# A change to a kernel

A Trainium2 kernel in raw Bass. Each change is traced through the code before it is run; then its result is given, and at the end why.

## The inputs

From the reference program:

~~~python
kernel_name = 'mk_adj_resnorm_d4_adj_r2_f84c0d'
~~~

The reference program's inputs, by name, type and shape:

~~~text
x: float32 [4096, 128]
adj: float32 [4096, 4096]
L0_gnn_w_global: float32 [1]
L0_gnn_w_local: float32 [4096]
L0_gnn_W_agg: float32 [128, 128]
L1_gnn_H_v: float32 [128, 1]
L2_gnn_W1: float32 [128, 16]
L2_gnn_W2: float32 [16, 128, 128]
L2_gnn_b: float32 [16, 128]
L3_gnn_W: float32 [128, 128]
L3_gnn_b: float32 [128]
~~~

## The kernel

This version passes the check below. Parts that the changes do not touch are left out, as marked.

~~~python
from contextlib import ExitStack
import concourse.bass as bass
from concourse import mybir
F32 = mybir.dt.float32
F32R = mybir.dt.float32r
BF16 = mybir.dt.bfloat16
ALU = mybir.AluOpType
ACT = mybir.ActivationFunctionType
P = 128
N = 4096
D = 128
TILES = N // P
GT = 4
GN = GT * P
GROUPS = N // GN
# ... lines 16 to 21 stand in the diff
BIG = 2.0 ** 80
def build(nc, x, adj_rows, adj_cols, w_global, w_local, w_agg, h_v, w1, w2, b2, w3t, b3, out):
    with ExitStack() as ctx:
        def sb(name, shape, dt=F32):
            return ctx.enter_context(nc.sbuf_tensor(name, shape, dt))
        def sem(name):
            return ctx.enter_context(nc.semaphore(name))
        KB = 1024
        arena = nc.sbuf_usable_end // 32 * 32 - 176 * KB
        def place(name, at_kb, shape, dt=F32):
            return nc.alloc_sbuf_tensor_at(name, shape, dt, offset=arena + at_kb * KB)
        XA = place("XA", 0, [P, TILES * D])
        XB = place("XB", 16, [P, TILES * D])
        SG = place("SG", 32, [P, TILES * D])
        h_hi = place("h_hi", 16, [P, TILES * D], F32R)
# ... lines 37 to 44 stand in the diff
        s_hi = place("s_hi", 144, [P, TILES * D], F32R)
        s_lo = place("s_lo", 160, [P, TILES * D], F32R)
        w2_sb = sb("w2_sb", [P, K * D])
        penalty = w2_sb[:, :].bitcast(BF16)
        acc_sb = sb("acc_sb", [P, 4, GN])
# ... lines 50 to 57 stand in the diff
        w1_sb = sb("w1_sb", [D, K])
        w1_hi = sb("w1_hi", [D, K], F32R)
        w1_lo = sb("w1_lo", [D, K], F32R)
        b2_sb = sb("b2_sb", [K, D])
        b3_sb = sb("b3_sb", [1, D])
        ones_row = sb("ones_row", [1, P])
        hv_sb = sb("hv_sb", [D, 1])
        hv_wide = sb("hv_wide", [D, P])
        gate = sb("gate", [P, TILES + 1])
        gate4 = sb("gate4", [P, GT])
        stats = sb("stats", [P, GT, 6])
        mv = sb("mv", [P, GT, 2])
        var4 = sb("var4", [P, GT])
        rstd = sb("rstd", [P, GT])
        minus_half = sb("minus_half", [P, GT])
        row_max = sb("row_max", [P, GT])
        neg_max = sb("neg_max", [P, GT])
        row_sum = sb("row_sum", [P, GT])
        has_edge = sb("has_edge", [P, GT])
        inv_sum = sb("inv_sum", [P, GT])
        node_all = sb("node_all", [P, TILES * K])
        node_cur = sb("node_cur", [P, K])
        node4 = sb("node4", [P, GT * K])
        nodeT_sb = sb("nodeT_sb", [K, GN])
        acc = ctx.enter_context(nc.psum_tensor("acc", [P, 4, GN], F32))
# ... lines 83 to 89 stand in the diff
        w2_landed = sem("w2_landed")
# ... lines 91 to 97 stand in the diff
        consts = sem("consts")
        gate_exp = sem("gate_exp")
        gate_step = sem("gate_step")
        hv_ready = sem("hv_ready")
        w1_hi_done = sem("w1_hi_done")
        w1_cut = sem("w1_cut")
        acc_saved = sem("acc_saved")
        nat_done = sem("nat_done")
        nat_read = sem("nat_read")
# ... lines 107 to 134 left out
        p_hi = sem("p_hi")
        p_lo = sem("p_lo")
        p_node = sem("p_node")
        p_node_saved = sem("p_node_saved")
        p_hw = sem("p_hw")
        p_hw_read = sem("p_hw_read")
        mix_done = sem("mix_done")
        mix_hi = sem("mix_hi")
        mix_lo = sem("mix_lo")
# ... lines 144 to 151 stand in the diff
            return cols(buf, t * D, D)
        def group(buf, g):
            return cols(buf, g * GN, GN)
        def bank_of(b):
            return acc[:, b, :] if isinstance(b, int) else acc[:, bass.ds(b, 1), :].rearrange("p o n -> p (o n)")
        def pair(r):
            return ring[:, 2 * r:2 * r + 2, :].rearrange("p a n -> p (a n)")
        block = ctx.enter_context(nc.Block())
        @block.sync
        def _(sp):
            def load(c, src, n, after=None, value=None):
                if after is not None:
                    sp.wait_ge(after, value)
                sp.dma_start(ring[:, c, :].rearrange("p (a n) -> p a n", a=src.shape[1]), src).then_inc(landed[c], 16)
            def columns(g, c):
                if isinstance(g, int):
                    return adj_cols[g:g + 1, :, c * SLOT:(c + 1) * SLOT].rearrange("o p n -> p o n")
                return adj_cols[bass.ds(g, 1), :, c * SLOT:(c + 1) * SLOT].rearrange("o p n -> p o n")
            def wide(t):
                part = slice(t * GN, (t + 1) * GN) if isinstance(t, int) else bass.ds(t * GN, GN)
                return adj_cols[0:4, :, part].rearrange("g p n -> p g n")
            def rows(t, half):
                return adj_rows[bass.ds(t, 1), :, half * SLOT:(half + 1) * SLOT].rearrange("o p n -> p o n")
            for c in range(CHUNKS):
                sp.dma_start(group(XA, c), group(x, c)).then_inc(x_landed[c], 16)
# ... lines 177 to 185 stand in the diff
            sp.wait_ge(max_done, TILES)
            sp.dma_start(w2_sb[:, :], w2).then_inc(w2_landed, 16)
            for c in range(CHUNKS):
# ... lines 189 to 206 stand in the diff
                             group(XA, g).rearrange("p (t d) -> p t d", d=D)).then_inc(stored, 16)
            sp.wait_ge(stored, 16 * GROUPS)
        @block.gpsimd
        def _(pool):
            pool.memset(ident[:, :], 0.0).then_inc(ident_zero, 1)
            pool.memset(minus_half[:, :], -0.5).then_inc(consts, 1)
            pool.memset(ones_row[:, :], 1.0).then_inc(consts, 1)
# ... lines 214 to 217 left out
            with pool.Fori(0, 4 * GROUPS) as e:
                pool.wait_ge(var_done, e + 1)
                pool.tensor_tensor(rstd[:, :], var4[:, :], minus_half[:, :], ALU.pow).then_inc(rstd_done, 1)
        @block.scalar
        def _(act):
            for dst, src in ((wagg_sb[:, :], w_agg), (gate[:, 0:TILES], w_local), (gate[:, TILES:TILES + 1], w_global),
# ... lines 224 to 234 stand in the diff
                    act.wait_ge(nat_done, turned_back)
                act.activation(acc_sb[:, k, :], bank, ACT.Copy).then_inc(acc_saved, 1)
            def keep_xn(e, dst):
                act.wait_ge(x_done, e + 1)
                act.activation(dst, xn[:, :, :].rearrange("p t d -> p (t d)"), ACT.Copy).then_inc(xn_kept, 1)
            def save_xT(n, first=False):
                act.wait_ge(xT_done, n + 1)
                if not first:
                    act.wait_ge(small_done, n)
                act.activation(xT_sb[:, :], xT[:, :], ACT.Copy).then_inc(xT_saved, 1)
            def save_scores(g):
                act.wait_ge(small_done, g + 1)
                act.activation(group(SG, g), turn[:, 0, :], ACT.Copy, scale=1.0 / BIG).then_inc(small_saved, 1)
# ... lines 248 to 263 stand in the diff
                    if c == 6:
                        keep_xn(g - 1, group(XB, g - 1))
                    if c == 7:
                        save_xT(g - 1, first=first)
            layer0(1)
# ... lines 269 to 275 stand in the diff
            keep_xn(last, group(XB, last))
            def exponential(g, r, first=False):
                act.wait_ge(negmax_done, g * GT + (r + 1))
                if r == 0 and not first:
                    act.wait_ge(inv_done, g)
                act.activation(pair(r), pair(r), ACT.Exp, bias=neg_max[:, r:r + 1], scale=BIG,
                               accum_out=row_sum[:, r:r + 1]).then_inc(exp_done, 1)
            def evict(g, r):
                for c in range(CHUNKS):
                    act.wait_ge(turned, g * (GT * CHUNKS) + (r * CHUNKS + c + 1))
                    act.activation(eT[:, r // 2, 4 * c:4 * c + 4, (r % 2) * P:(r % 2 + 1) * P],
                                   turn[:, c % 2, :].rearrange("p (a n) -> p a n", a=4), ACT.Copy).then_inc(evicted, 1)
            def layer1(g, first=False, last=False):
                for r in range(GT):
                    if r < GT - 1:
                        exponential(g, r + 1)
                    elif not last:
                        exponential(g + 1, 0)
                    evict(g, r)
                    if r == 1 and not first:
                        save_acc(weighed, g * 2, bank_of((g + 3) % 4), turned_back=g + (GROUPS - 1))
            exponential(0, 0, first=True)
            layer1(0, first=True)
            with act.Fori(1, GROUPS - 1) as g:
                layer1(g)
            layer1(GROUPS - 1, last=True)
# ... lines 302 to 320 stand in the diff
                    act.wait_ge(nodeT_done, g)
                act.activation(node4[:, :], cols(node_all, g * (GT * K), GT * K), ACT.Copy).then_inc(node4_done, 1)
            def node_turned(g):
                act.wait_ge(nodeT_done, g + 1)
                act.wait_ge(nat_done, g + 2 * GROUPS)
                act.activation(nodeT_sb[:, :], xT[0:K, :], ACT.Copy).then_inc(nodeT_saved, 1)
            def h_high(g):
                act.wait_ge(small_done, g + (GROUPS + 1))
                act.activation(group(h_hi, g), turn[:, 0, :], ACT.Copy).then_inc(small_saved, 1)
# ... lines 330 to 341 stand in the diff
                    if c == 6:
                        keep_xn(g - 4 + 2 * GROUPS, group(XA, g - 4))
                    if c == 7:
                        save_xT(g - 4 + GROUPS)
            act.wait_ge(mix_done, TILES)
            layer2(4)
            with act.Fori(5, GROUPS) as g:
# ... lines 349 to 360 stand in the diff
                if t % 4 == 1:
                    node_turned(k)
                if t % 4 == 3:
                    keep_xn(k + 2 * GROUPS, group(XA, k))
                    save_xT(k + GROUPS)
# ... lines 366 to 383 stand in the diff
            def three(dst, x_hi, x_lo, m_hi, m_lo, start, stop):
                pe.matmul(dst, x_hi, m_hi, start=start, stop=False)
# ... lines 386 to 397 stand in the diff
                    pe.wait_ge(nat_read, e)
                for q in range(GT):
                    mm = pe.matmul(nat[:, q * D:(q + 1) * D], acc_sb[:, k, q * P:(q + 1) * P], weight[:, :],
                                   start=True, stop=not extra)
                    if extra:
                        mm = pe.matmul(nat[:, q * D:(q + 1) * D], nodeT_sb[:, q * P:(q + 1) * P], b2_sb[:, :],
                                       start=False, stop=True)
                mm.then_inc(nat_done, 1)
            def turn_x(e):
                pe.wait_ge(x_done, e + 1)
                for q in range(GT):
                    mm = pe.transpose(xT[:, q * P:(q + 1) * P], xn[:, q, :], ident[:, :])
                mm.then_inc(xT_done, 1)
            def scores(g):
                pe.wait_ge(xT_saved, g + 1)
                if not (isinstance(g, int) and g == 0):
                    pe.wait_ge(small_saved, g)
# ... lines 415 to 428 stand in the diff
                        turn_x(g - 1)
                    if c == 7:
                        scores(g - 1)
            layer0(1, four_ago=False)
            with pe.Fori(2, 4) as g:
                layer0(g, four_ago=False)
            with pe.Fori(4, GROUPS) as g:
# ... lines 436 to 440 left out
            def turn_rows(g, r, c):
                if c == 0:
                    pe.wait_ge(exp_done, g * GT + (r + 1))
                if not (isinstance(g, int) and g == 0 and r == 0 and c < 2):
                    pe.wait_ge(evicted, g * (GT * CHUNKS) + (r * CHUNKS + c - 1))
                for a in range(4):
                    mm = pe.transpose(turn[:, c % 2, a * P:(a + 1) * P],
                                      pair(r)[:, (4 * c + a) * P:(4 * c + a + 1) * P], ident[:, :])
                mm.then_inc(turned, 1)
            def weigh(g, half, ts, bank):
                for t in ts:
                    if t == 0 and half == 0:
                        pe.wait_ge(acc_saved, g + (GROUPS - 3))
                    if t % 4 == 0:
                        pe.wait_ge(evicted, g * (GT * CHUNKS) + ((2 * half + 1) * CHUNKS + t // 4 + 1))
                    mm = pe.matmul(bank[:, half * PN:(half + 1) * PN], tile(XB, t), eT[:, half, t, :],
                                   start=(t == 0), stop=(t == TILES - 1))
                    if t == TILES - 1:
                        mm.then_inc(weighed, 1)
            def layer1(g, first=False):
                for r in range(GT):
                    for c in range(CHUNKS):
                        turn_rows(g, r, c)
                        ts = range((r % 2) * 16 + 2 * c, (r % 2) * 16 + 2 * c + 2)
                        if r < 2 and not first:
                            weigh(g - 1, 1, ts, bank_of((g + 3) % 4))
                        if r >= 2:
                            weigh(g, 0, ts, bank_of(g % 4))
                    if r == 2 and not first:
                        turn_back(g + (GROUPS - 1), 0, ident)
            pe.wait_ge(xn_kept, GROUPS)
            layer1(0, first=True)
            with pe.Fori(1, GROUPS) as g:
                layer1(g)
            def turn_tile(t):
                if t >= TILES - GT:
                    pe.wait_ge(x_done, 2 * GROUPS)
                elif t == 0:
                    pe.wait_ge(x_done, 2 * GROUPS - 2)
                elif t == TILES - 2 * GT:
                    pe.wait_ge(x_done, 2 * GROUPS - 1)
                if t >= 1:
                    pe.wait_ge(p_lo, t)
                pe.transpose(xT[:, 0:P], tile(XA, t), ident[:, :]).then_inc(p_xT, 1)
            def node(t):
# ... lines 486 to 521 stand in the diff
                        bases(t + 2, k)
            def turn_node(g):
                pe.wait_ge(node4_done, g + 1)
                pe.wait_ge(xT_saved, g + GROUPS)
                for q in range(GT):
                    mm = pe.transpose(xT[0:K, q * P:(q + 1) * P], node4[:, q * K:(q + 1) * K], ident[:, :])
                mm.then_inc(nodeT_done, 1)
            def project(g):
                pe.wait_ge(xT_saved, g + (GROUPS + 1))
                pe.wait_ge(small_saved, g + GROUPS)
                if not (isinstance(g, int) and g == 0):
                    pe.wait_ge(h_lo_done, g)
                for q in range(GT):
                    pe.matmul(turn[:, 0, q * D:(q + 1) * D], xT_sb[:, q * P:(q + 1) * P], w3t_sb[:, :],
                              start=True, stop=False)
                    mm = pe.matmul(turn[:, 0, q * D:(q + 1) * D], ones_row[:, :], b3_sb[:, :],
                                   start=False, stop=True)
                mm.then_inc(small_done, 1)
            def layer2(g):
                for c in range(CHUNKS):
# ... lines 542 to 548 stand in the diff
                    if c == 6:
                        turn_x(g + (2 * GROUPS - 4))
                    if c == 7:
                        project(g - 4)
            pe.wait_ge(mix_lo, TILES)
            layer2(4)
            with pe.Fori(5, GROUPS) as g:
                layer2(g)
            pe.wait_ge(acc_saved, 3 * GROUPS)
            for t in range(TILES):
# ... lines 559 to 561 left out
                if k < GROUPS:
                    if t % 4 == 0:
                        turn_node(k)
                    if t % 4 == 1:
                        pe.wait_ge(nodeT_saved, k + 1)
                        turn_back(k + 2 * GROUPS, k - 4, ident, extra=True)
                    if t % 4 == 3:
# ... lines 569 to 599 stand in the diff
                bn.then_inc(stats_done, 1)
            def norm_var(e):
                dve.wait_ge(stats_done, e + 1)
                dve.sem_inc(waited, 1)
                for q in range(GT):
                    bn = dve.bn_aggr(mv[:, q, :], stats[:, q, :])
# ... lines 606 to 608 left out
            def norm_out(e, dst):
                dve.wait_ge(rstd_done, e + 1)
                for q in range(GT):
                    ts = dve.tensor_scalar(dst(q), y[:, q, :], mv[:, q, 0:1], rstd[:, q:q + 1],
                                           ALU.subtract, ALU.mult)
                ts.then_inc(x_done, 1)
            def in_xn(q):
                return xn[:, q, :]
            def in_place(g):
                return lambda q: cols(XA, g * GN + q * D, D)
            for c in range(CHUNKS):
# ... lines 620 to 626 stand in the diff
            dve.tensor_tensor(w1_lo[:, :], w1_sb[:, :], w1_hi[:, :].bitcast(F32), ALU.subtract).then_inc(w1_cut, 1)
            dve.wait_ge(gate_exp, 1)
            dve.tensor_scalar(gate[:, :], gate[:, :], 1.0, None, ALU.add).then_inc(gate_step, 1)
            dve.wait_ge(gate_step, 1)
            dve.reciprocal(gate[:, :], gate[:, :]).then_inc(gate_step, 1)
            dve.wait_ge(gate_step, 2)
            dve.tensor_scalar(gate[:, 0:TILES], gate[:, 0:TILES], gate[:, TILES:TILES + 1], None,
                              ALU.mult).then_inc(gate_step, 1)
            dve.wait_ge(gate_step, 3)
            def residual0(g):
                dve.tensor_copy(gate4[:, :], cols(gate, g * GT, GT)).then_inc(y_part, 1)
                dve.wait_ge(nat_done, g + 1)
                dve.scalar_tensor_tensor(out=flat_y, in0=nat[:, :], scalar=0.0, in1=group(XA, g),
                                         op0=ALU.max, op1=ALU.subtract).then_inc(nat_read, 1)
                dve.wait_ge(nat_read, g + 1)
# ... lines 642 to 645 left out
            def stats0(g):
                dve.wait_ge(y_part, g * 2 + 2)
                dve.scalar_tensor_tensor(out=flat_y, in0=group(XA, g), scalar=2.0, in1=flat_y,
                                         op0=ALU.mult, op1=ALU.add).then_inc(y_done, 1)
                dve.wait_ge(y_done, g + 1)
                norm_stats(g)
# ... lines 652 to 658 stand in the diff
                        stats0(g - 1)
                    if c == 4:
                        norm_var(g - 1)
                    if c == 5:
                        if not first:
                            dve.wait_ge(xn_kept, g - 1)
                        norm_out(g - 1, in_xn)
            layer0(1)
            with dve.Fori(2, GROUPS) as g:
# ... lines 668 to 673 left out
            def logits(g, r):
# ... lines 675 to 677 left out
                if not (isinstance(g, int) and g == 0 and r == 0):
                    dve.wait_ge(max_done, n)
                dve.tensor_scalar(penalty, pair(r), 0.0, -1.0, ALU.is_equal, ALU.mult).then_inc(pen_done, 1)
                if isinstance(g, int) and g == 0 and r == 0:
# ... lines 682 to 689 left out
                if not (isinstance(g, int) and g == 0):
# ... lines 691 to 693 left out
            def edges(g):
                if not (isinstance(g, int) and g == 0):
# ... lines 696 to 703 left out
            def finish1(g):
# ... lines 705 to 707 left out
                for q in range(GT):
                    st = dve.scalar_tensor_tensor(out=y[:, q, :], in0=nat[:, q * D:(q + 1) * D],
                                                  scalar=inv_sum[:, q:q + 1], in1=cols(XB, g * GN + q * D, D),
                                                  op0=ALU.mult, op1=ALU.add)
                st.then_inc(nat_read, 1)
                dve.wait_ge(nat_read, e + 1)
# ... lines 714 to 725 left out
            with dve.Fori(2, GROUPS) as g:
                logits(g, 0)
                finish1(g - 2)
                inverse(g - 1)
                for r in range(1, GT):
                    logits(g, r)
                edges(g)
            finish1(GROUPS - 2)
# ... lines 734 to 743 stand in the diff
                dve.wait_ge(p_node_saved, t + 1)
                for c in range(4):
                    dve.wait_ge(p_hw, t * 4 + (c + 1))
                    dve.tensor_tensor(terms[:, 4 * c:4 * c + 4, :],
# ... lines 748 to 753 stand in the diff
            def mixture_low(t):
# ... lines 755 to 770 stand in the diff
                dve.wait_ge(x_done, e)
                dve.wait_ge(nat_done, e + 1)
                dve.scalar_tensor_tensor(out=flat_y, in0=nat[:, :], scalar=0.0, in1=group(XA, g),
                                         op0=ALU.max, op1=ALU.add).then_inc(nat_read, 1)
            def h_low(g):
                dve.wait_ge(small_saved, g + (GROUPS + 1))
                dve.tensor_tensor(group(h_lo, g), turn[:, 0, :], group(h_hi, g).bitcast(F32),
                                  ALU.subtract).then_inc(h_lo_done, 1)
            def out2(g):
                dve.wait_ge(xT_done, g + GROUPS)
                dve.wait_ge(xn_kept, g + GROUPS)
                norm_out(g + 2 * GROUPS, in_xn)
# ... lines 783 to 789 stand in the diff
                        residual2(g - 4)
                    if c == 3:
                        dve.wait_ge(nat_read, g + (2 * GROUPS - 3))
                        norm_stats(g + (2 * GROUPS - 4))
                    if c == 4:
                        norm_var(g + (2 * GROUPS - 4))
                    if c == 5:
                        out2(g - 4)
            layer2(4)
# ... lines 799 to 805 stand in the diff
                if t % 4 == 1:
                    residual2(k)
                    dve.wait_ge(nat_read, k + 2 * GROUPS + 1)
                    norm_stats(k + 2 * GROUPS)
                if t % 4 == 2:
                    norm_var(k + 2 * GROUPS)
                    out2(k)
# ... lines 813 to 819 stand in the diff
                dve.wait_ge(nat_done, e + 1)
                dve.tensor_tensor(flat_y, nat[:, :], group(XA, g), ALU.add).then_inc(nat_read, 1)
            def stats3(g):
                dve.wait_ge(nat_read, g + (3 * GROUPS + 1))
                norm_stats(g + 3 * GROUPS)
# ... lines 825 to 831 stand in the diff
                            residual3(e)
                            stats3(e)
                        if c in (3, 6):
                            norm_var(e + 3 * GROUPS)
                        if c in (4, 7):
                            norm_out(e + 3 * GROUPS, in_place(e))
            with dve.Fori(4, GROUPS - 1) as g:
# ... lines 839 to 845 left out
def kernel(**inputs):
# ... lines 847 to 851 left out
    laid = {
        "x": a["x"].reshape(TILES, P, D).transpose(1, 0, 2).reshape(P, TILES * D),
        "adj_rows": adj.reshape(TILES, P, N),
        "adj_cols": adj.reshape(GROUPS, GN, TILES, P).transpose(0, 3, 2, 1).reshape(GROUPS, P, TILES * GN),
        "w_global": np.broadcast_to(a["L0_gnn_w_global"].reshape(1, 1), (P, 1)),
        "w_local": a["L0_gnn_w_local"].reshape(TILES, P).T,
# ... lines 858 to 860 left out
        "w2": a["L2_gnn_W2"].transpose(1, 0, 2).reshape(D, K * D),
# ... lines 862 to 875 left out
~~~

## The check

Each version is built for the chip and then run in the instruction-level simulator with its race detector on. The run must end, and the outputs must be finite and agree with the reference within bounds. A version can fail by a data race, a semaphore race, a deadlock, NaN or inf, wrong values, a read of memory that it has not written, or a refusal by the build. The simulator fills memory that was never written with NaN and refuses most reads of bytes that still belong to an earlier tile.

## Change 1, to the kernel above

~~~diff
--- before.py
+++ after.py
@@ -16,6 +16,8 @@
 SLOT = 2048
 RING = 8
 PN = 2 * P
+CUT = SLOT // 2
+ROUND = 2 * RING
 CHUNKS = RING
 K = 16
 EPS = 1e-5
@@ -37,8 +39,8 @@
         h_lo = place("h_lo", 32, [P, TILES * D], F32R)
         ring = place("ring", 48, [P, RING, SLOT])
         eT = place("eT", 112, [P, 2, TILES, PN])
-        a_hi = place("a_hi", 112, [P, 2, SLOT], F32R)
-        a_lo = place("a_lo", 128, [P, 2, SLOT], F32R)
+        a_hi = place("a_hi", 112, [P, 4, CUT], F32R)
+        a_lo = place("a_lo", 128, [P, 4, CUT], F32R)
         w2_hi = place("w2_hi", 112, [D, K * D], F32R)
         w2_lo = place("w2_lo", 120, [D, K * D], F32R)
         terms = place("terms", 128, [P, K, D])
@@ -50,8 +52,8 @@
         y = sb("y", [P, GT, D])
         xn = sb("xn", [P, GT, D])
         xT_sb = sb("xT_sb", [P, GN])
-        tT_hi = sb("tT_hi", [P, P], F32R)
-        tT_lo = sb("tT_lo", [P, P], F32R)
+        tT_hi = sb("tT_hi", [P, 2, P], F32R)
+        tT_lo = sb("tT_lo", [P, 2, P], F32R)
         ident = sb("ident", [P, P])
         wagg_sb = sb("wagg_sb", [D, D])
         w3t_sb = sb("w3t_sb", [D, D])
@@ -83,7 +85,7 @@
         turn = ctx.enter_context(nc.psum_tensor("turn", [P, 2, GN], F32))
         nat = ctx.enter_context(nc.psum_tensor("nat", [P, GN], F32))
         xT = ctx.enter_context(nc.psum_tensor("xT", [P, GN], F32))
-        nodeps = xT[:, 256:256 + K]
+        nodeps = nat[:, 0:K]
         landed = [sem(f"landed{i}") for i in range(RING)]
         x_landed = [sem(f"x_landed{i}") for i in range(CHUNKS)]
         small_landed = sem("small_landed")
@@ -91,7 +93,7 @@
         stored = sem("stored")
         hi_done = sem("hi_done")
         lo_done = sem("lo_done")
-        slot_used = sem("slot_used")
+        used = sem("used")
         x_hi_done = sem("x_hi_done")
         x_lo_done = sem("x_lo_done")
         ident_zero = sem("ident_zero")
@@ -144,8 +146,11 @@
         node4_done = sem("node4_done")
         nodeT_done = sem("nodeT_done")
         nodeT_saved = sem("nodeT_saved")
-        CUT2, CUT3 = 64, 96
-        USED2, USED2B, USED3 = 64, 96, 128
+        CUT2 = GROUPS * ROUND
+        CUT3 = CUT2 + 4 * ROUND
+        USED2 = CUT2
+        USED2B = USED2 + TILES
+        USED3 = USED2B + 4 * ROUND
         def cols(buf, start, width):
             return buf[:, start:start + width] if isinstance(start, int) else buf[:, bass.ds(start, width)]
         def tile(buf, t):
@@ -177,9 +182,9 @@
                 load(c, columns(0, c), 0)
             with sp.Fori(1, GROUPS) as g:
                 for c in range(CHUNKS):
-                    load(c, columns(g, c), g, lo_done, g * RING + (c + 1 - RING))
+                    load(c, columns(g, c), g, lo_done, g * ROUND + (2 * (c + 1) - ROUND))
             for c in range(CHUNKS):
-                load(c, rows(c // 2, c % 2), GROUPS, lo_done, GROUPS * RING + (c + 1 - RING))
+                load(c, rows(c // 2, c % 2), GROUPS, lo_done, (GROUPS - 1) * ROUND + 2 * (c + 1))
             with sp.Fori(1, GROUPS) as g:
                 for c in range(CHUNKS):
                     load(c, rows(g * GT + c // 2, c % 2), g + GROUPS, turned, (g - 1) * (GT * CHUNKS) + 4 * (c + 1))
@@ -189,18 +194,18 @@
                 load(c, wide(c), 16, turned, (GROUPS - 1) * (GT * CHUNKS) + 4 * (c + 1))
             with sp.Fori(1, 4) as m:
                 for c in range(CHUNKS):
-                    load(c, wide(m * CHUNKS + c), m + 16, slot_used, (m - 1) * RING + (USED2 + c + 1))
+                    load(c, wide(m * CHUNKS + c), m + 16, used, (m - 1) * RING + (USED2 + c + 1))
             for c in range(CHUNKS):
-                load(c, columns(4, c), 20, slot_used, 3 * RING + (USED2 + c + 1))
+                load(c, columns(4, c), 20, used, 3 * RING + (USED2 + c + 1))
             with sp.Fori(5, GROUPS) as g:
                 for c in range(CHUNKS):
-                    load(c, columns(g, c), g + 16, lo_done, (g - 5) * RING + (CUT2 + c + 1))
+                    load(c, columns(g, c), g + 16, lo_done, (g - 5) * ROUND + (CUT2 + 2 * (c + 1)))
             with sp.Fori(0, 4) as m:
                 for c in range(CHUNKS):
-                    load(c, wide(m * CHUNKS + c), m + 24, lo_done, m * RING + (CUT3 - RING + c + 1))
+                    load(c, wide(m * CHUNKS + c), m + 24, lo_done, m * ROUND + (CUT3 - ROUND + 2 * (c + 1)))
             with sp.Fori(4, GROUPS) as g:
                 for c in range(CHUNKS):
-                    load(c, columns(g, c), g + 24, lo_done, g * RING + (CUT3 - RING + c + 1))
+                    load(c, columns(g, c), g + 24, lo_done, g * ROUND + (CUT3 - ROUND + 2 * (c + 1)))
             with sp.Fori(0, GROUPS) as g:
                 sp.wait_ge(x_done, g + (3 * GROUPS + 1))
                 sp.dma_start(out[bass.ds(g, 1), :, :, :].rearrange("o t p d -> p (o t) d"),
@@ -224,11 +229,13 @@
                              (hv_sb[:, :], h_v), (w1_sb[:, :], w1), (b2_sb[:, :], b2), (w3t_sb[:, :], w3t),
                              (b3_sb[:, :], b3)):
                 act.dma_start(dst, src).then_inc(small_landed, 16)
-            def high(c, rounds, free, b):
+            def high(c, rounds, before):
                 act.wait_ge(landed[c], rounds * 16)
-                if free is not None:
-                    act.wait_ge(slot_used, free)
-                act.activation(a_hi[:, b, :], ring[:, c, :], ACT.Copy).then_inc(hi_done, 1)
+                for h in range(2):
+                    if before is not None and not (isinstance(before, int) and before + h < 4):
+                        act.wait_ge(used, before + (h - 3))
+                    act.activation(a_hi[:, (2 * c + h) % 4, :], ring[:, c, h * CUT:(h + 1) * CUT],
+                                   ACT.Copy).then_inc(hi_done, 1)
             def save_acc(complete, value, bank, k=0, turned_back=None):
                 act.wait_ge(complete, value)
                 if turned_back is not None:
@@ -248,16 +255,16 @@
             for c in range(CHUNKS):
                 act.wait_ge(x_landed[c], 16)
                 act.activation(group(s_hi, c), group(XA, c), ACT.Copy).then_inc(x_hi_done, 1)
-                high(c, 1, c - 1 if c >= 2 else None, c % 2)
+                high(c, 1, 2 * c)
             act.wait_ge(small_landed, 16 * 8)
             act.activation(gate[:, :], gate[:, :], ACT.Exp, scale=-1.0).then_inc(gate_exp, 1)
             act.activation(w1_hi[:, :], w1_sb[:, :], ACT.Copy).then_inc(w1_hi_done, 1)
             def layer0(g):
                 first = isinstance(g, int)
                 for c in range(CHUNKS):
-                    high(c, g + 1, g * RING + (c - 1), c % 2)
+                    high(c, g + 1, g * ROUND + 2 * c)
                     if c == 1:
-                        save_acc(slot_used, g * RING, bank_of(0 if first else (g - 1) % 4),
+                        save_acc(used, g * ROUND, bank_of(0 if first else (g - 1) % 4),
                                  turned_back=None if first else g - 1)
                         if not first:
                             save_scores(g - 2)
@@ -269,7 +276,7 @@
             with act.Fori(2, GROUPS) as g:
                 layer0(g)
             last = GROUPS - 1
-            save_acc(slot_used, GROUPS * RING, bank_of(last % 4), turned_back=last)
+            save_acc(used, GROUPS * ROUND, bank_of(last % 4), turned_back=last)
             save_scores(last - 1)
             save_xT(last)
             save_scores(last)
@@ -302,19 +309,22 @@
             act.wait_ge(w2_landed, 16)
             act.wait_ge(weighed, 2 * GROUPS - 1)
             act.activation(w2_hi[:, :], w2_sb[:, :], ACT.Copy).then_inc(w2_hi_done, 1)
-            def tile_high(t):
+            def tile_high(t, b):
                 act.wait_ge(p_xT, t + 1)
-                if not (isinstance(t, int) and t == 0):
-                    act.wait_ge(p_hw, t * 4)
-                act.activation(tT_hi[:, :], xT[:, 0:P], ACT.Copy).then_inc(p_hi, 1)
+                if not (isinstance(t, int) and t < 2):
+                    act.wait_ge(p_hw, t * 4 - 4)
+                act.activation(tT_hi[:, b, :], xT[:, 0:P], ACT.Copy).then_inc(p_hi, 1)
             def mixture_high(t):
                 act.wait_ge(mix_done, t + 1)
                 act.activation(tile(s_hi, t), tile(SG, t), ACT.Copy).then_inc(mix_hi, 1)
-            tile_high(0)
+            tile_high(0, 0)
+            tile_high(1, 1)
             save_acc(weighed, 2 * GROUPS, acc[:, 3, :], turned_back=2 * GROUPS - 1)
-            with act.Fori(1, TILES) as t:
-                tile_high(t)
-                mixture_high(t - 1)
+            with act.Fori(1, TILES // 2) as u:
+                for b in range(2):
+                    tile_high(u * 2 + b, b)
+                    mixture_high(u * 2 + (b - 2))
+            mixture_high(TILES - 2)
             mixture_high(TILES - 1)
             def node_in(g, first=False):
                 if not first:
@@ -330,12 +340,11 @@
             def layer2(g):
                 first = isinstance(g, int)
                 for c in range(CHUNKS):
-                    free = None if first and c < 2 else (g - 4) * RING + (USED2B + c - 1)
-                    high(c, g + 17, free, c % 2)
+                    high(c, g + 17, None if first and c < 2 else (g - 4) * ROUND + (USED2B + 2 * c))
                     if c == 0:
                         node_in(g - 4, first=first)
                     if c == 1:
-                        save_acc(slot_used, USED2B, bank_of(g - 4), turned_back=g - 4 + 2 * GROUPS)
+                        save_acc(used, USED2B, bank_of(g - 4), turned_back=g - 4 + 2 * GROUPS)
                         node_turned(g - 4)
                         if not first:
                             h_high(g - 5)
@@ -349,12 +358,12 @@
                 layer2(g)
             act.wait_ge(nat_done, 2 * GROUPS + 4)
             for k in range(3):
-                save_acc(slot_used, USED2B + (k + 1) * RING, acc[:, k, :], k)
+                save_acc(used, USED2B + (k + 1) * ROUND, acc[:, k, :], k)
             for t in range(2 * RING):
-                high(t % RING, 25 + t // RING, USED3 + t - 1, t % 2)
+                high(t % RING, 25 + t // RING, USED3 + 2 * t)
                 k = 4 + t // 4
                 if t == 1:
-                    save_acc(slot_used, USED3, acc[:, 3, :], 3)
+                    save_acc(used, USED3, acc[:, 3, :], 3)
                 if t % 4 == 0:
                     h_high(k - 1)
                     node_in(k)
@@ -366,18 +375,18 @@
             h_high(7)
             with act.Fori(2, 4) as m:
                 for c in range(CHUNKS):
-                    high(c, m + 25, m * RING + (USED3 + c - 1), c % 2)
+                    high(c, m + 25, m * ROUND + (USED3 + 2 * c))
             with act.Fori(4, GROUPS - 1) as g:
                 for c in range(CHUNKS):
-                    high(c, g + 25, g * RING + (USED3 + c - 1), c % 2)
+                    high(c, g + 25, g * ROUND + (USED3 + 2 * c))
                     if c in (1, 4):
                         e = (g - 4) * 2 + c // 4
-                        save_acc(slot_used, g * RING + USED3, bank_of(e % 4), c // 4, turned_back=e + (3 * GROUPS - 1))
+                        save_acc(used, g * ROUND + USED3, bank_of(e % 4), c // 4, turned_back=e + (3 * GROUPS - 1))
             for c in range(CHUNKS):
-                high(c, GROUPS - 1 + 25, (GROUPS - 1) * RING + (USED3 + c - 1), c % 2)
+                high(c, GROUPS - 1 + 25, (GROUPS - 1) * ROUND + (USED3 + 2 * c))
                 if c == 1:
-                    save_acc(slot_used, USED3 + 7 * RING, acc[:, 2, :], 2)
-            save_acc(slot_used, USED3 + 8 * RING, acc[:, 3, :], 3)
+                    save_acc(used, USED3 + 7 * ROUND, acc[:, 2, :], 2)
+            save_acc(used, USED3 + 8 * ROUND, acc[:, 3, :], 3)
         @block.tensor
         def _(pe):
             pe.wait_ge(consts, 3)
@@ -386,12 +395,14 @@
                 pe.matmul(dst, x_hi, m_lo, start=False, stop=False)
                 return pe.matmul(dst, x_lo, m_hi, start=False, stop=stop)
             def group_chunk(cut, c, hi, lo, bank):
-                pe.wait_ge(lo_done, cut)
-                for a in range(4):
-                    t = 4 * c + a
-                    mm = three(bank, tile(hi, t), tile(lo, t), a_hi[:, c % 2, a * GN:(a + 1) * GN],
-                               a_lo[:, c % 2, a * GN:(a + 1) * GN], t == 0, t == TILES - 1)
-                mm.then_inc(slot_used, 1)
+                for h in range(2):
+                    pe.wait_ge(lo_done, cut + (h + 1))
+                    b = (2 * c + h) % 4
+                    for a in range(2):
+                        t = 4 * c + 2 * h + a
+                        mm = three(bank, tile(hi, t), tile(lo, t), a_hi[:, b, a * GN:(a + 1) * GN],
+                                   a_lo[:, b, a * GN:(a + 1) * GN], t == 0, t == TILES - 1)
+                    mm.then_inc(used, 1)
             def turn_back(e, k, weight, extra=False):
                 pe.wait_ge(acc_saved, e + 1)
                 if not (isinstance(e, int) and e == 0):
@@ -415,14 +426,14 @@
                 pe.matmul(turn[:, 0, :], hv_wide[:, :], xT_sb[:, :], start=True, stop=True).then_inc(small_done, 1)
             for c in range(CHUNKS):
                 pe.wait_ge(x_lo_done, c + 1)
-                group_chunk(c + 1, c, s_hi, s_lo, acc[:, 0, :])
+                group_chunk(2 * c, c, s_hi, s_lo, acc[:, 0, :])
             pe.wait_ge(small_landed, 16 * 8)
             pe.wait_ge(hv_ready, 1)
             def layer0(g, four_ago=True):
                 if four_ago:
                     pe.wait_ge(acc_saved, g - 3)
                 for c in range(CHUNKS):
-                    group_chunk(g * RING + (c + 1), c, s_hi, s_lo, bank_of(g % 4))
+                    group_chunk(g * ROUND + 2 * c, c, s_hi, s_lo, bank_of(g % 4))
                     if c == 1:
                         turn_back(g - 1, 0, wagg_sb)
                     if c == 6:
@@ -486,36 +497,41 @@
                 pe.wait_ge(p_lo, t + 1)
                 if t >= 1:
                     pe.wait_ge(p_node_saved, t)
-                three(nodeps, tT_hi[:, :], tT_lo[:, :], w1_hi[:, :], w1_lo[:, :], True, True).then_inc(p_node, 1)
+                if t == 0:
+                    pe.wait_ge(nat_read, 2 * GROUPS - 1)
+                if t == 2:
+                    pe.wait_ge(nat_read, 2 * GROUPS)
+                three(nodeps, tT_hi[:, t % 2, :], tT_lo[:, t % 2, :], w1_hi[:, :], w1_lo[:, :], True, True).then_inc(p_node, 1)
             def bases(t, c):
                 n = 4 * t + c
                 if n >= 2:
                     pe.wait_ge(p_hw_read, n - 1)
                 part = slice(c * GN, (c + 1) * GN)
-                three(turn[:, c % 2, :], tT_hi[:, :], tT_lo[:, :], w2_hi[:, part], w2_lo[:, part],
+                three(turn[:, c % 2, :], tT_hi[:, t % 2, :], tT_lo[:, t % 2, :], w2_hi[:, part], w2_lo[:, part],
                       True, True).then_inc(p_hw, 1)
             turn_tile(0)
             weigh(GROUPS - 1, 1, range(TILES), acc[:, 3, :])
             pe.wait_ge(w1_cut, 1)
             pe.wait_ge(w2_cut, 1)
             for t in range(2):
-                if t:
-                    turn_tile(t)
+                if t == 0:
+                    turn_tile(1)
                 node(t)
                 for c in range(4):
                     bases(t, c)
+            pe.wait_ge(p_node_saved, 2)
             turn_back(2 * GROUPS - 1, 0, ident)
-            pe.wait_ge(acc_saved, 2 * GROUPS)
+            turn_tile(2)
             for t in range(TILES):
-                if t + 2 < TILES:
-                    turn_tile(t + 2)
+                if t + 3 < TILES:
+                    turn_tile(t + 3)
                 pe.wait_ge(landed[t % RING], 16 * (2 * GROUPS + t // RING + 1))
                 pe.wait_ge(mix_done, t + 1)
                 for k in range(4):
                     mm = pe.matmul(acc[:, k, :], tile(SG, t), ring[:, t % RING, k * GN:(k + 1) * GN],
                                    start=(t == 0), stop=(t == TILES - 1))
                     if k == 3:
-                        mm.then_inc(slot_used, 1)
+                        mm.then_inc(used, 1)
                     if t + 2 < TILES:
                         if k == 0:
                             node(t + 2)
@@ -542,7 +558,7 @@
                     if c == 0:
                         turn_node(g - 4)
                         pe.wait_ge(acc_saved, g + (2 * GROUPS - 3))
-                    group_chunk((g - 4) * RING + (CUT2 + c + 1), c, s_hi, s_lo, bank_of(g - 4))
+                    group_chunk((g - 4) * ROUND + (CUT2 + 2 * c), c, s_hi, s_lo, bank_of(g - 4))
                     if c == 1:
                         pe.wait_ge(nodeT_saved, g - 3)
                         turn_back(g + (2 * GROUPS - 4), 0, ident, extra=True)
@@ -569,31 +585,35 @@
                         turn_x(k + 2 * GROUPS)
                 if t % 4 == 0:
                     pe.wait_ge(h_lo_done, t // GT + 1)
-                pe.wait_ge(lo_done, CUT3 + t + 1)
-                for a, (st, mv_) in enumerate(((h_hi, a_hi), (h_hi, a_lo), (h_lo, a_hi))):
-                    for b in range(4):
-                        mm = pe.matmul(acc[:, b, :], tile(st, t), mv_[:, t % 2, b * GN:(b + 1) * GN],
-                                       start=(t == 0 and a == 0), stop=(t == TILES - 1 and a == 2))
-                mm.then_inc(slot_used, 1)
+                for h in range(2):
+                    pe.wait_ge(lo_done, CUT3 + 2 * t + h + 1)
+                    for a, (still, moving) in enumerate(((h_hi, a_hi), (h_hi, a_lo), (h_lo, a_hi))):
+                        for b in range(2):
+                            mm = pe.matmul(acc[:, 2 * h + b, :], tile(still, t),
+                                           moving[:, (2 * t + h) % 4, b * GN:(b + 1) * GN],
+                                           start=(t == 0 and a == 0), stop=(t == TILES - 1 and a == 2))
+                    mm.then_inc(used, 1)
             with pe.Fori(4, GROUPS - 1) as g:
                 for c in range(CHUNKS):
                     if c == 0:
                         pe.wait_ge(acc_saved, (g - 4) * 2 + (3 * GROUPS + 1))
-                    group_chunk(g * RING + (CUT3 + c + 1), c, h_hi, h_lo, bank_of(g - 4))
+                    group_chunk(g * ROUND + (CUT3 + 2 * c), c, h_hi, h_lo, bank_of(g - 4))
                     if c in (2, 5):
                         turn_back((g - 4) * 2 + (3 * GROUPS + c // 4), c // 4, ident)
             for c in range(CHUNKS):
-                group_chunk((GROUPS - 1) * RING + (CUT3 + c + 1), c, h_hi, h_lo, acc[:, 3, :])
+                group_chunk((GROUPS - 1) * ROUND + (CUT3 + 2 * c), c, h_hi, h_lo, acc[:, 3, :])
                 if c == 2:
                     turn_back(3 * GROUPS + 6, 2, ident)
             turn_back(3 * GROUPS + 7, 3, ident)
         @block.vector
         def _(dve):
             flat_y = y[:, :, :].rearrange("p t d -> p (t d)")
-            def low(c, cut, b):
-                dve.wait_ge(hi_done, cut)
-                dve.tensor_tensor(a_lo[:, b, :], ring[:, c, :], a_hi[:, b, :].bitcast(F32),
-                                  ALU.subtract).then_inc(lo_done, 1)
+            def low(c, cut):
+                for h in range(2):
+                    b = (2 * c + h) % 4
+                    dve.wait_ge(hi_done, cut + (h + 1))
+                    dve.tensor_tensor(a_lo[:, b, :], ring[:, c, h * CUT:(h + 1) * CUT], a_hi[:, b, :].bitcast(F32),
+                                      ALU.subtract).then_inc(lo_done, 1)
             def norm_stats(e):
                 for q in range(GT):
                     bn = dve.bn_stats(stats[:, q, :], y[:, q, :])
@@ -620,7 +640,7 @@
                 dve.wait_ge(x_hi_done, c + 1)
                 dve.tensor_tensor(group(s_lo, c), group(XA, c), group(s_hi, c).bitcast(F32),
                                   ALU.subtract).then_inc(x_lo_done, 1)
-                low(c, c + 1, c % 2)
+                low(c, 2 * c)
             dve.wait_ge(small_landed, 16 * 8)
             dve.tensor_copy(hv_wide[:, :], hv_sb[:, 0:1].to_broadcast([D, P])).then_inc(hv_ready, 1)
             dve.wait_ge(w1_hi_done, 1)
@@ -652,7 +672,7 @@
             def layer0(g):
                 first = isinstance(g, int)
                 for c in range(CHUNKS):
-                    low(c, g * RING + (c + 1), c % 2)
+                    low(c, g * ROUND + 2 * c)
                     if c == 2:
                         residual0(g - 1)
                     if c == 3:
@@ -734,10 +754,13 @@
             inverse(GROUPS - 1)
             dve.wait_ge(w2_hi_done, 1)
             dve.tensor_tensor(w2_lo[:, :], w2_sb[:, :], w2_hi[:, :].bitcast(F32), ALU.subtract).then_inc(w2_cut, 1)
-            def tile_low(t):
+            def tile_low(t, b):
                 dve.wait_ge(p_hi, t + 1)
-                dve.tensor_tensor(tT_lo[:, :], xT[:, 0:P], tT_hi[:, :].bitcast(F32), ALU.subtract).then_inc(p_lo, 1)
-            def mixture(t):
+                dve.tensor_tensor(tT_lo[:, b, :], xT[:, 0:P], tT_hi[:, b, :].bitcast(F32),
+                                  ALU.subtract).then_inc(p_lo, 1)
+            def mixture_terms(t):
+                if not (isinstance(t, int) and t == 0):
+                    dve.wait_ge(mix_done, t)
                 dve.wait_ge(p_node, t + 1)
                 dve.tensor_copy(node_cur[:, :], nodeps)
                 dve.tensor_copy(cols(node_all, t * K, K), nodeps).then_inc(p_node_saved, 1)
@@ -748,6 +771,7 @@
                                       turn[:, c % 2, :].rearrange("p (k f) -> p k f", k=4),
                                       node_cur[:, 4 * c:4 * c + 4].rearrange("p (k o) -> p k o", o=1).to_broadcast([P, 4, D]),
                                       ALU.mult).then_inc(p_hw_read, 1)
+            def mixture_sum(t):
                 dve.wait_ge(p_hw_read, t * 4 + 4)
                 dve.tensor_reduce(tile(SG, t), terms[:, :, :].rearrange("p k f -> p f k"),
                                   mybir.AxisListType.X, ALU.add).then_inc(mix_done, 1)
@@ -755,16 +779,27 @@
                 dve.wait_ge(mix_hi, t + 1)
                 dve.tensor_tensor(tile(s_lo, t), tile(SG, t), tile(s_hi, t).bitcast(F32),
                                   ALU.subtract).then_inc(mix_lo, 1)
-            tile_low(0)
-            mixture(0)
-            tile_low(1)
-            mixture(1)
-            mixture_low(0)
+            tile_low(0, 0)
+            for t in range(2):
+                mixture_terms(t)
+                if t == 0:
+                    tile_low(1, 1)
+                mixture_sum(t)
             finish1(GROUPS - 1)
-            with dve.Fori(2, TILES) as t:
-                tile_low(t)
-                mixture(t)
-                mixture_low(t - 1)
+            tile_low(2, 0)
+            with dve.Fori(1, TILES // 2 - 1) as u:
+                for b in range(2):
+                    mixture_terms(u * 2 + b)
+                    tile_low(u * 2 + (b + 1), (b + 1) % 2)
+                    mixture_sum(u * 2 + b)
+                    mixture_low(u * 2 + (b - 2))
+            for t in (TILES - 2, TILES - 1):
+                mixture_terms(t)
+                if t == TILES - 2:
+                    tile_low(TILES - 1, 1)
+                mixture_sum(t)
+                mixture_low(t - 2)
+            mixture_low(TILES - 2)
             mixture_low(TILES - 1)
             def residual2(g):
                 e = g + 2 * GROUPS
@@ -783,7 +818,7 @@
             def layer2(g):
                 first = isinstance(g, int)
                 for c in range(CHUNKS):
-                    low(c, (g - 4) * RING + (CUT2 + c + 1), c % 2)
+                    low(c, (g - 4) * ROUND + (CUT2 + 2 * c))
                     if c == 1 and not first:
                         h_low(g - 5)
                     if c == 2:
@@ -799,7 +834,7 @@
             with dve.Fori(5, GROUPS) as g:
                 layer2(g)
             for t in range(2 * RING):
-                low(t % RING, CUT3 + t + 1, t % 2)
+                low(t % RING, CUT3 + 2 * t)
                 k = 4 + t // 4
                 if t % 4 == 0:
                     h_low(k - 1)
@@ -813,7 +848,7 @@
             h_low(7)
             with dve.Fori(2, 4) as m:
                 for c in range(CHUNKS):
-                    low(c, m * RING + (CUT3 + c + 1), c % 2)
+                    low(c, m * ROUND + (CUT3 + 2 * c))
             def residual3(g):
                 e = g + 3 * GROUPS
                 dve.wait_ge(x_done, e)
@@ -825,7 +860,7 @@
             dve.wait_ge(xn_kept, 2 * GROUPS)
             def layer3(g, epilogues):
                 for c in range(CHUNKS):
-                    low(c, g * RING + (CUT3 + c + 1), c % 2)
+                    low(c, g * ROUND + (CUT3 + 2 * c))
                     if c >= 2 and (c - 2) // 3 < len(epilogues):
                         e = epilogues[(c - 2) // 3]
                         if c in (2, 5):
~~~

### Trace

1. The hunks in order:
- `CUT = 1024` and `ROUND = 16` are new. `a_hi` and `a_lo` go from `[P, 2, SLOT]` to `[P, 4, CUT]` at 112 and 128 KiB.
- `tT_hi` and `tT_lo` go from `[P, P]` to `[P, 2, P]`.
- `nodeps` moves from `xT[:, 256:272]` to `nat[:, 0:K]`.
- `slot_used` becomes `used`. `CUT2/CUT3/USED2/USED2B/USED3` are recomputed.
- SP load thresholds on `lo_done` and `used` change.
- ACT: `high` works in halves; `tile_high(t, b)`, the mixture loop and the `save_acc` thresholds change.
- PE: `group_chunk` works in halves; `node`, `bases`, the `turn_tile` lookahead and the layer-3 wide loop change.
- DVE: `low` works in halves; `mixture` is split into terms and sum; `tile_low` runs one tile ahead.

2. Counts. Layer 0 gives 8 × 16 = 128 increments on `hi_done`, `lo_done` and `used`. `CUT2 = 128` and `USED2 = 128` agree. The mixture adds 32 to `used` only, so `USED2B = 160`. Layer 2 adds 4 × 16 = 64, so `CUT3 = 192` and `USED3 = 224`. Layer 3's wide part gives 64 and each later group 16, matching `g * ROUND + USED3` at g = 4, which is 288.

3. Is an `a_hi` quarter overwritten early? Half i goes to buffer i % 4 and waits `used >= i - 3`, so half i-4 has been consumed. Halves 0 to 3 skip the wait. Half 4 waits 1. In layer0(1), c = 1, h = 1 waits 16 + 3 - 3 = 16, all of group 0. In layer 3, t = 0, h = 0 waits 221, and t = 1, h = 1 waits 224. `low` writes the same quarter of `a_lo` only after `hi_done`, so it inherits the order. This closes on `act.wait_ge(used, before + (h - 3))`.

4. Does the first layer-2 round, with `None` for c < 2, overwrite live data? `a_hi` covers `w2_hi/w2_lo`, and `a_lo` covers `terms`. ACT first executes `act.wait_ge(mix_done, TILES)`, after every `bases` product has been consumed. It closes.

5. Can `save_acc` at c or t = 1 deadlock with PE? Before layer 3, PE waits `acc_saved >= 24`. The 24th save is `save_acc(used, USED3, acc[:, 3, :], 3)`, after `high` for t = 0 and 1, whose largest wait is 224. PE has reached 224 by then. In layer2(5), the c = 1 wait is 16 + 160 + 3 - 3 = 176, which PE meets with group 4. No cycle.

6. SP reloads: g = 1, c = 0 waits `lo_done` 2, both halves of that slot. The first eight row loads wait 112 + 2(c+1). The load at g = 5, c = 7 waits 144. The first layer-3 load waits 178, both halves of slot 0 in the last layer-2 group. Each `low` follows its `high`, so the slot has no reader left.

7. Half indexing: `group_chunk` takes t = 4c + 2h + a with column a × 512 in the quarter, matching `ring[:, c, h * CUT:...]`. In the wide loop, half h feeds banks 2h and 2h + 1, the same column blocks. The buffer `(2 * t + h) % 4` equals `(2 * c + h) % 4` for c = t % 8.

8. Does `nodeps` in `nat` collide? node(0) waits `nat_read` 15. After node(1), PE waits `p_node_saved` 2 before `turn_back(15)`. node(2) waits `nat_read` 16, which `finish1(7)` raises. From then on `p_node_saved` t guards each rewrite. No bank conflict arises between PE and DVE.

9. Is `tT` reused safely? tile_high(2) waits `p_hw` 4: all of bases(0), and node(0) which precedes it. The Trainium skill's TensorE page states that matmuls complete in program order. tile_high(31) waits 120, the end of tile 29. `tile_low` follows by `p_hi`. `xT` is rewritten only after `p_lo` t, the end of both its readers.

10. Does the lookahead deadlock? At PE iteration 0, turn_tile(3) waits `p_lo` 3 from tile_low(2). DVE issues that after finish1(7), whose `turn_back(15)` PE has already issued. In a middle trip, t = 10, turn_tile(13) needs tile_low(12), after mixture_terms(11), whose bases came in iteration 9. tile_high(12) waits `p_hw` 44, also met. The DVE loop u = 1..14 covers sums 2..29, with tile_low 3..30; the tail covers 30 and 31. `mixture_low` runs 0..31, as does `mixture_high`. `terms` reuse is guarded by `mix_done` t. No cycle.

11. Space. The arena takes 176 KiB, ending at `nc.sbuf_usable_end` rounded down; every `sb` tensor must fit below it. The SBUF skill page gives about 208 KiB usable, 224 minus 16, leaving 32 KiB = 32768 bytes. Rows per partition, padded to 32:
- `w2_sb` 8192, `acc_sb` 8192: 16384.
- `y`, `xn`, `xT_sb`: 6144, total 22528.
- `tT_hi`, `tT_lo`: now 1024 each, total 24576.
- `ident`, `wagg_sb`, `w3t_sb`: 1536, total 26112.
- three `w1` tensors: 192, total 26304.
- `b2_sb`, `b3_sb`, `ones_row`: 1536, total 27840.
- `hv_sb` 32, `hv_wide` 512, `gate` 160: total 28544.
- `gate4` 32, `stats` 96, `mv` 32: total 28704.
- eight `[P, GT]` tensors at 32: total 28960.
- `node_all` 2048, `node_cur` 64, `node4` 256, `nodeT_sb` 2048: total 33376.

12. Before the change the total was 33376 - 1024 = 32352, with a few hundred bytes spare. Now it exceeds 32768 by 608. Does padding decide it? Without padding the sum falls by 28 + 28 + 16 + 8 × 16 = 200, to 33176, still 408 over. Narrow tensors such as `b3_sb` reserve their bytes on every partition. All `sb` contexts stay open until the end, so nothing is given back. The last one, `nodeT_sb`, has nowhere to go below `XA`. The exact value of `sbuf_usable_end` is not printed; the finding rests on 208 KiB.

13. Weighing: the schedule, counts, buffer reuse and bank moves all close. The one fault found is the 1 KiB growth of `tT_hi` and `tT_lo`, which overfills the 32 KiB below the arena. It would be met at allocation, before any instruction runs, so the forecast is a refusal by the build for lack of space. Should the usable end lie 608 bytes or more higher, the version would be expected to pass, the riskiest access being `nodeps` in `nat`, closed by `pe.wait_ge(nat_read, 2 * GROUPS)`.

Verdict before the run: the build refuses it (chance of passing: 33 in 100).

### Result

The version read memory that it had not written, or went out of bounds.

~~~text
RuntimeError: Attempt to read data for sbuf tensor XA_49 (id: 6) accessed memory that's potentially conflicting with
  - nodeT_sb (line 28, 
~~~

## Trying a fix

Steps 11 and 12 located this: `nodeT_sb`, the last `sb` tensor, runs into `XA`, as the cut message says, though in a read rather than at allocation. `tT_hi` and `tT_lo` must leave the stack; 136 to 144 KiB is idle while they live.

~~~diff
--- before.py
+++ after.py
@@ -53,6 +53,6 @@
         xn = sb("xn", [P, GT, D])
         xT_sb = sb("xT_sb", [P, GN])
-        tT_hi = sb("tT_hi", [P, 2, P], F32R)
-        tT_lo = sb("tT_lo", [P, 2, P], F32R)
+        tT_hi = place("tT_hi", 136, [P, 2, P], F32R)
+        tT_lo = place("tT_lo", 137, [P, 2, P], F32R)
         ident = sb("ident", [P, P])
         wagg_sb = sb("wagg_sb", [D, D])
~~~

The stack falls to 31328 bytes, 1024 below the passing version. The new risk is aliasing with `eT` and `a_lo`. ACT waits `weighed` 15, the last read of `eT` half 0, before `tile_high(0, 0)`; `tile_low` follows by `p_hi`. `low` overwrites 136 KiB only after DVE has waited for the last `p_hw`. `terms` ends at 136 KiB and `s_hi` starts at 144. A hidden fault in the mixture schedule remains possible. Chance of passing: 88 in 100.

The patched version passed the check.

The run confirms that taking `tT_hi` and `tT_lo` off the `sb` stack cures the overlap; the patched version was not run on a chip. Both tensors keep their two halves, so the change loses nothing, though the pair now depends on the order around `eT` and `a_lo`. "must leave the stack" is too strong: placing only one frees 1024 bytes, all that the change had added. No run tested the moves separately.

## Why change 1 failed

The deciding rule, from the code and the message: hand-placed offsets are not kept apart from the `sb` tensors. `place` hands a bare offset to `alloc_sbuf_tensor_at`, so no build refusal came, and the conflict showed at a read of `XA`. Before the change the smaller `tT` pair kept the stack below `arena`.

A chip would be harmed (not run). `node_turned(0)` writes all of `nodeT_sb`, hence the first bytes of `XA` on partitions 0 to 15. `residual2(0)` waits for `nat_done`, whose `turn_back` follows `nodeT_saved`, then reads `group(XA, 0)`: overwritten values.

The trace in hindsight. Step 13 went wrong. Steps 11 and 12 found the overflow, and their sums hold on recount, but step 13 concluded "a refusal by the build for lack of space". It assumed that the allocator knows about the arena.

The printed code speaks against that. The passing kernel already places `XB` and `h_hi` both at 16, and `eT` and `a_hi` both at 112, without refusal. `arena` is measured down from the usable end, and no printed line of the failing version compares it with the end of the `sb` tensors. Step 12's "has nowhere to go below `XA`" should have continued: the tensor goes into `XA`. The check's own text says that most reads of bytes that still belong to an earlier tile are refused, which points to a refused read in the simulator and not to the build.

The trace named no second fault, and the patched version showed none in the check.

To carry over. When a change adds or enlarges an `sb` tensor, or lowers a placed offset, in a kernel that also places tensors by hand with `alloc_sbuf_tensor_at`, add up the `sb` bytes against the lowest placed offset. An excess can overlap the placed tensor without a build refusal, so follow who writes and reads the shared bytes.
